# A change to a kernel

A Trainium2 kernel in raw Bass. Each change is traced through the code before it is run; then its result is given, and at the end why.

## The inputs

The reference program's inputs, by name, type and shape:

~~~text
L0_attn_x: float32 [16, 256, 128]
L0_attn_W_qkv: float32 [384, 128]
L0_attn_W_out: float32 [128, 128]
L0_ffn_centroids: float32 [16, 128]
L0_ffn_expert_biases: float32 [16]
L0_ffn_Wr: float32 [16, 128, 128]
L0_ffn_br: float32 [16, 128]
L0_ffn_Ws: float32 [2, 128, 128]
L0_ffn_bs: float32 [2, 128]
L1_attn_ln_gamma: float32 [128]
L1_attn_ln_beta: float32 [128]
L1_attn_w_qkv: float32 [128, 3072]
L1_attn_w_out: float32 [1024, 128]
L1_ffn_w1_w: float32 [512, 128]
L1_ffn_w1_s: float32 [512]
L1_ffn_w2_w: float32 [512, 128]
L1_ffn_w2_s: float32 [512]
L1_ffn_h1_w: float32 [512, 512]
L1_ffn_h1_s: float32 [512]
L1_ffn_h2_w: float32 [512, 512]
L1_ffn_h2_s: float32 [512]
L1_ffn_w3_w: float32 [128, 512]
L1_ffn_w3_s: float32 [128]
~~~

## The kernel

This version passes the check below. Parts that the changes do not touch are left out, as marked.

~~~python
import concourse.bass as bass
from concourse import mybir
from contextlib import ExitStack
def block_kernel(nc, x, w, const, out):
    F32 = mybir.dt.float32
    F32R = mybir.dt.float32r
    U32 = mybir.dt.uint32
    ALU = mybir.AluOpType
    ACT = mybir.ActivationFunctionType
    AX = mybir.AxisListType
    P = 128
    SEQS, LEN, E = x.shape
# ... lines 13 to 32 left out
    with ctx:
# ... lines 34 to 154 left out
        n_xnT = [None, *(sem(f"n_xnT{r}") for r in range(1, 5))]
        v_chain = [None, *(sem(f"v_chain{r}") for r in range(1, 5))]
        p_chain = [None, *(sem(f"p_chain{r}") for r in range(1, 5))]
        def reached(count):
            return max(count, 0) if isinstance(count, int) else count
        def at_most_all(count):
            return min(count, SEQS) if isinstance(count, int) else count
# ... lines 162 to 166 left out
        def i_is(i, *ns):
            return isinstance(i, int) and i in ns
# ... lines 169 to 245 left out
                    if final:
                        ins.then_inc(n_xn[r], 1)
                return piece
            pieces = [*with_aggregate(post_stats), post_apply]
            for k in range(PRE[r]):
                pieces += [*with_aggregate(pre_stats(k)), pre_apply(k)]
            return pieces
        def norm_marks(r):
            return T * ROUNDS[r] + (T if PRE[r] == 2 else 0)
        def rstd_pool(pool, r, i, k):
            wait_apart(pool, n_stats[r], i * ROUNDS[r] + k + 1, s_nhalf, 1)
            nc.gpsimd.tensor_scalar(ve[:, :], mv[:, :, 1], EPS, None, ALU.add).then_inc(p_chain[r], 1)
            pool.wait_ge(p_chain[r], i * ROUNDS[r] + k + 1)
            nc.gpsimd.tensor_tensor(rstd[:, :], ve[:, :], nhalf[:, 0:T], ALU.pow).then_inc(n_rstd[r], 1)
        def residual_pool(pool, r, i):
            pool.wait_ge(n_yn[r], i + 1)
            xs = seq_tiles(X, i)
            nc.gpsimd.tensor_tensor(xs, xs, yn[:, :, :], ALU.add).then_inc(n_x[r], 1)
        def norm_pool(pool, r, i, k):
            rstd_pool(pool, r, i, k)
            if k == 0 and POST[r]:
                residual_pool(pool, r, i)
        def norm_tensor(pe, r, i, NT=NT):
            pe.wait_ge(n_xn[r], i + 1)
            pe.wait_ge(n_xnT[r], reached(i))
            for t in range(T):
                ins = nc.tensor.transpose(NT[:, t * P:(t + 1) * P], xn[:, t, :], ident[:, :])
            ins.then_inc(n_tp[r], 1)
        def norm_scalar(act, r, i, NT=NT):
            act.wait_ge(n_tp[r], i + 1)
            if r == 2:
                ins = nc.scalar.activation(seq_cols(XnT, i), NT, ACT.Identity, bias=gb[:, 1:2], scale=gb[:, 0:1])
            else:
                ins = nc.scalar.activation(seq_cols(XnT, i), NT, ACT.Copy)
            ins.then_inc(n_xnT[r], 1)
        def pool_xT(pool, l, i, p):
            last_use, per_seq = ((a_v, 1), (b_sh, 1))[l]
            pool.wait_ge(last_use, reached(per_seq * (i - 1)))
            if l == MOE and i_is(i, 0, 1):
                pool.wait_ge(a_v, SEQS)
                pool.wait_ge(n_xnT[1], i + 1)
            nc.gpsimd.tensor_copy(xT[:, p, :], seq_cols(XnT, i)).then_inc(x_ready[l], 1)
        carve = carver(la_work, LA_WORK)
        VA, HW = LA_D + 1, 32
        neg = carve(BLK)
        ex = carve(BLK)
        qk = carve(2, BLK)
        qblk = carve(2, LA_PER_GROUP, LEN)
        va = carve(2, T, LA_HEADS * HW)
        at_all = carve(T * LA_GROUPS * LA_PER_GROUP * P)
        at = at_all.rearrange("p (t g j l) -> p t g j l", t=T, g=LA_GROUPS, j=LA_PER_GROUP)
        ktok = carve(P)
        state = carve(LA_HEADS, HW)
        den = carve(LA_HEADS)
        rden = carve(LA_HEADS)
        o = carve(T, E)
        oT = carve(LEN)
        nt = carve(BLK)
        QKB, TB, NB = bank[1], bank[2], bank[3]
        KTB = TB[:, 256:256 + P]
        STB = TB[:, 256:256 + LA_HEADS * VA].rearrange("p (h c) -> p h c", c=VA)
        SC = bank[4:8]
        NH = NB[:, :].rearrange("p (h c) -> p h c", c=HW)
        a_neg, a_exp, a_feat, a_qb, a_va = (
            sem(n) for n in ("a_neg", "a_exp", "a_feat", "a_qb", "a_va"))
        a_s, a_m, a_me, a_ma = (sem(n) for n in ("a_s", "a_m", "a_me", "a_ma"))
        a_kt, a_ktok, a_sg, a_state = (sem(n) for n in ("a_kt", "a_ktok", "a_sg", "a_state"))
        a_nd, a_nt, a_tn, a_den, a_rden, a_o, a_ot, a_oT = (
            sem(n) for n in ("a_nd", "a_nt", "a_tn", "a_den", "a_rden", "a_o", "a_ot", "a_oT"))
        G4 = LA_GROUPS
        GROUP_ROWS = LA_PER_GROUP * LA_D
        def tiles_done(i, t):
            return T * i + t + 1
        def la_qk_tensor(pe, i, p):
            pe.wait_ge(x_ready[LA], i + 1)
            pe.wait_ge(a_feat, reached(i))
            nc.tensor.matmul(QKB[:, 0:LEN], la_qkv[:, 0:E], xT[:, p, :], start=True, stop=True)
            nc.tensor.matmul(QKB[:, LEN:2 * LEN], la_qkv[:, E:2 * E], xT[:, p, :], start=True, stop=True)\
                .then_inc(a_qk, 1)
        def la_v_tensor(pe, i, p):
            pe.wait_ge(x_ready[LA], i + 1)
            pe.wait_ge(a_va, reached(i))
            pe.wait_ge(a_state, reached(i - 1))
            pe.wait_ge(n_xnT[1], reached(i - 3))
            for t in range(T):
                ins = nc.tensor.matmul(TB[:, t * E:(t + 1) * E], xT[:, p, t * P:(t + 1) * P],
                                       la_qkv[:, 2 * E:3 * E], start=True, stop=True)
            ins.then_inc(a_v, 1)
        def la_feat_vector(dve, i, p, part):
            if part == 0:
                dve.wait_ge(a_qk, i + 1)
                dve.wait_ge(a_exp, reached(i))
                nc.vector.tensor_scalar(neg, QKB[:, :], 0.0, None, ALU.min).then_inc(a_neg, 1)
            else:
                dve.wait_ge(a_exp, i + 1)
                dve.wait_ge(a_nd, reached(T * (i - 1)))
                nc.vector.scalar_tensor_tensor(qk[:, p, :], QKB[:, :], 0.0, ex, ALU.max, ALU.add)\
                    .then_inc(a_feat, 1)
        def la_exp_scalar(act, i):
            act.wait_ge(a_neg, i + 1)
            act.wait_ge(a_feat, reached(i))
            nc.scalar.activation(ex, neg, ACT.Exp).then_inc(a_exp, 1)
        def la_v_scalar(act, i, p):
            act.wait_ge(a_v, i + 1)
            act.wait_ge(a_nd, reached(T * (i - 1)))
            nc.scalar.activation(va[:, p, :, :].rearrange("p t (h c) -> p (t h) c", c=HW)[:, :, 0:LA_D],
                                 TB[:, 0:T * E].rearrange("p (a c) -> p a c", c=LA_D), ACT.Copy)\
                .then_inc(a_va, 1)
        def la_blocks_scalar(act, i, p):
            act.wait_ge(a_feat, i + 1)
            act.wait_ge(a_nd, reached(T * (i - 1)))
            for j in range(LA_PER_GROUP):
                ins = nc.scalar.activation(qblk[:, p, j, :], qk[:, p, 0:LEN], ACT.Copy, scale=hm[:, j:j + 1])
            ins.then_inc(a_qb, 1)
        def la_scores_tensor(pe, i, p, t):
            if t == 0:
                pe.wait_ge(a_qb, i + 1)
            pe.wait_ge(a_m, reached((G4 - 1) * (T * i + t)))
            pe.wait_ge(a_me, reached(T * i + t))
            for g in range(LA_GROUPS):
                rows = slice(g * GROUP_ROWS, (g + 1) * GROUP_ROWS)
                nc.tensor.matmul(SC[g][:, :], qk[rows, p, LEN + t * P:LEN + (t + 1) * P],
                                 qblk[rows, p, :, t * P:(t + 1) * P], start=True, stop=True).then_inc(a_s, 1)
        tri4 = tri[:, :].rearrange("p (o l) -> p o l", o=1).to_broadcast([P, LA_PER_GROUP, P])
        def la_mask_vector(dve, i, t, g):
            dve.wait_ge(a_s, G4 * (T * i + t) + g + 1)
            dve.wait_ge(a_nd, reached(tiles_done(i - 1, t)))
            nc.vector.tensor_tensor(at[:, t, g, :, :], SC[g][:, :].rearrange("p (j l) -> p j l", j=LA_PER_GROUP),
                                    tri4, ALU.mult).then_inc(a_m, 1)
        def la_mask_scalar(act, i, t):
            act.wait_ge(a_s, G4 * (T * i + t) + 1)
            act.wait_ge(a_nd, reached(tiles_done(i - 1, t)))
            nc.scalar.activation(at[:, t, 0, :, :], SC[0][:, :].rearrange("p (j l) -> p j l", j=LA_PER_GROUP), ACT.Copy)\
                .then_inc(a_me, 1)
        def la_mask_pool(pool, i, t):
            wait_apart(pool, a_me, tiles_done(i, t), s_nhalf, 1)
            nc.gpsimd.tensor_tensor(at[:, t, 0, :, :], at[:, t, 0, :, :], tri4, ALU.mult).then_inc(a_ma, 1)
        def la_ktok_tensor(pe, i, p):
            pe.wait_ge(a_va, at_most_all(i + 2))
            pe.wait_ge(a_oT, reached(i))
            pe.wait_ge(a_feat, i + 1)
            nc.tensor.transpose(KTB, qk[:, p, LEN:LEN + P], ident[:, :]).then_inc(a_kt, 1)
        def la_ktok_scalar(act, i):
            act.wait_ge(a_kt, i + 1)
            act.wait_ge(a_sg, reached(i))
            nc.scalar.activation(ktok, KTB, ACT.Copy).then_inc(a_ktok, 1)
        def la_state_tensor(pe, i, p):
            pe.wait_ge(a_ktok, i + 1)
            nc.tensor.matmul(STB, ktok, va[:, p, 0, :].rearrange("p (h c) -> p h c", c=HW)[:, :, 0:VA],
                             start=True, stop=True).then_inc(a_sg, 1)
        def la_state_vector(dve, i):
            dve.wait_ge(a_sg, i + 1)
            dve.wait_ge(a_nd, reached(T * i))
            nc.vector.tensor_tensor(state[:, :, 0:VA], STB, sm[:, :, :], ALU.mult).then_inc(a_state, 1)
        def la_sums_tensor(pe, i, p, t):
            pe.wait_ge(a_o, reached(T * i + t))
            pe.wait_ge(a_va, i + 1)
            if t == 1:
                pe.wait_ge(a_state, i + 1)
                for g in range(LA_GROUPS):
                    nc.tensor.matmul(NB[:, g * P:(g + 1) * P],
                                     state[:, G4 * g:G4 * (g + 1), :].rearrange("p h c -> p (h c)"),
                                     qk[:, p, P:2 * P], start=(g == 0), stop=False)
            pe.wait_ge(a_m, (G4 - 1) * tiles_done(i, t))
            pe.wait_ge(a_ma, tiles_done(i, t))
            for g in range(LA_GROUPS):
                for j in range(LA_PER_GROUP):
# ... lines 413 to 436 left out
        def la_turn_tensor(pe, i):
            pe.wait_ge(a_o, T * (i + 1))
            pe.wait_ge(a_va, at_most_all(i + 3))
# ... lines 440 to 446 left out
        def la_out_tensor(pe, i):
            pe.wait_ge(a_oT, i + 1)
            pe.wait_ge(n_yn[1], reached(i))
            for t in range(T):
                ins = nc.tensor.matmul(Yt[:, t, :], oT[:, t * P:(t + 1) * P], la_out[:, :], start=True, stop=True)
            ins.then_inc(y_ready[LA], 1)
# ... lines 453 to 501 left out
        LA_LAG, LA_TURN_LAG = 2, 3
# ... lines 503 to 691 left out
        def sa_input_pool(pool, i, p):
            pool.wait_ge(n_xnT[2], i + 1)
# ... lines 694 to 791 left out
        def sa_turn_tensor(pe, i, a, j):
            n = i * QUADS + a
            pe.wait_ge(c_pn if j == 0 else c_pna, n + 1 if j == 0 else (QUAD - 1) * n + j)
            more = not i_is(i, SEQS - 1)
            if j == 0:
                if more:
# ... lines 798 to 800 left out
            elif j == 1:
                if more:
# ... lines 803 to 807 left out
            else:
                if more:
# ... lines 810 to 924 left out
        def ffn_input_vector(dve, i):
            dve.wait_ge(n_xnT[3], i + 1)
# ... lines 927 to 984 left out
        def ffn_out_tensor(pe, i):
            pe.wait_ge(d_a2, 2 * (i + 1))
            pe.wait_ge(y_ready[FFN], reached(i))
            if i_is(i, 0):
                pe.wait_ge(n_xnT[3], SEQS)
# ... lines 990 to 1038 left out
        def _(pool):
# ... lines 1040 to 1078 left out
            for i in range(SEQS - LA_LAG, SEQS):
                for k in range(ROUNDS[1]):
                    norm_pool(pool, 1, i, k)
            for i in range(SEQS - LA_LAG, SEQS):
                ffn_excess_pool(pool, i, i % 2)
            pool.wait_ge(n_xnT[1], SEQS)
            moe_far_pool(pool, 0, FAR)
            def moe_step(i, p):
                lag = not i_is(i, 0)
                if lag:
                    rstd_pool(pool, 2, i - 1, 0)
                if not i_is(i, SEQS - 2, SEQS - 1):
                    pool_xT(pool, MOE, i + 2, p)
                if lag:
                    residual_pool(pool, 2, i - 1)
                    rstd_pool(pool, 2, i - 1, 1)
                moe_far_pool(pool, i, 4 + FAR)
                if lag:
                    rstd_pool(pool, 2, i - 1, 2)
                if not i_is(i, SEQS - 1):
                    moe_far_pool(pool, i + 1, FAR)
            over_sequences(pool, moe_step)
            sa_input_pool(pool, 0, 0)
            sa_input_pool(pool, 1, 1)
            for a, kind in FIRST_UNITS:
                if kind == "v":
                    continue
                sa_rope_pool(pool, 0, 0, a, kind)
                if (a, kind) in SA_FIRST_ROUNDS:
                    norm_pool(pool, 2, SEQS - 1, SA_FIRST_ROUNDS.index((a, kind)))
            def sa_step(i, p):
                more = not (i_is(i, SEQS - 1))
                for a in range(QUADS):
                    two = behind(i, 2)
                    if a == 0 and two is not None:
                        rstd_pool(pool, 3, two, 0)
                    if a == 1 and two is not None:
                        residual_pool(pool, 3, two)
                    if a == 2 and two is not None:
                        rstd_pool(pool, 3, two, 1)
                    if a == SA_INPUT_SLOT and not i_is(i, SEQS - 2, SEQS - 1):
                        sa_input_pool(pool, i + 2, p)
                    sa_norm_pool(pool, i, a, 0)
                    if more:
                        sa_rope_pool(pool, i + 1, 1 - p, a, "q")
                    if more:
                        sa_rope_pool(pool, i + 1, 1 - p, a, "k")
            over_sequences(pool, sa_step, 4)
            for i in (SEQS - 2, SEQS - 1):
                for k in range(ROUNDS[3]):
                    norm_pool(pool, 3, i, k)
            def ffn_step(i, p):
                if not (i_is(i, 0)):
                    norm_pool(pool, 4, i - 1, 0)
            over_sequences(pool, ffn_step)
            norm_pool(pool, 4, SEQS - 1, 0)
        @block.vector
        def _(dve):
            chains = [Chain(dve, v_chain[r], n) for r, n in enumerate(
                (norm_marks(0), norm_marks(1), norm_marks(2), norm_marks(3), norm_marks(4)))]
            def run_piece(r, pieces, k, i, p):
                ch = chains[r]
                if k == 0:
                    ch.begin(i)
                ch.i = i
                pieces[k](i, p)
                if k == len(pieces) - 1:
                    ch.end()
            nc.vector.memset(va.rearrange("p a t c -> p (a t c)"), 0.0).then_inc(s_va, 1)
            nc.vector.memset(state.rearrange("p h c -> p (h c)"), 0.0).then_inc(s_va, 1)
            dve.wait_ge(s_va, 2)
            nc.vector.memset(va.rearrange("p a t (h c) -> p (a t h) c", c=HW)[:, :, LA_D:VA], 1.0).then_inc(s_va, 1)
            first_stats_vector(dve, 0)
            for c in range(CHUNKS):
                if c < CHUNKS - 1:
                    first_stats_vector(dve, c + 1)
                first_apply_vector(dve, c)
            dve.wait_ge(s_const, 16 * 7)
            for part in range(2):
                la_feat_vector(dve, 0, 0, part)
# ... lines 1159 to 1164 stand in the diff
                if not i_is(i, 0, 1, 2):
                    run_piece(1, n1, 3, i - LA_TURN_LAG, 1 - p)
# ... lines 1167 to 1182 stand in the diff
                if not i_is(i, 0, 1):
                    run_piece(1, n1, 2, i - LA_LAG, p)
            over_sequences(dve, la_step, 4)
            rch = Chain(dve, b_rch, MOE_ROUTER_MARKS)
            rch.begin(0)
            dve.wait_ge(s_gp, 2)
            for part in range(MOE_EXP_PART):
                moe_router_vector(dve, rch, 0, 0, part)
            dve.wait_ge(s_w[MOE], 16 * 4)
            nc.vector.tensor_tensor(Wsh[:, :], WsT[:, 0, :], WsT[:, 1, :], ALU.add).then_inc(s_wsh, 1)
            dve.wait_ge(s_wsh, 1)
            dve.wait_ge(s_ident, 16)
            nc.vector.scalar_tensor_tensor(Wsh[:, :], Wsh[:, :], 0.5, ident[:, :], ALU.mult, ALU.add).then_inc(s_wsh, 1)
            la_step(SEQS, 0)
            run_piece(1, n1, 3, SEQS - 2, 0)
            for part in range(MOE_EXP_PART, MOE_ROUTER_PARTS):
                moe_router_vector(dve, rch, 0, 0, part)
            rch.end()
            for k in range(len(n1)):
                run_piece(1, n1, k, SEQS - 1, 1)
            moe_low_vector(dve, 0, 0)
            for k in range(FAR):
                moe_scaled_vector(dve, 0, k)
            rch.begin(1)
            for part in range(MOE_EXP_PART):
                moe_router_vector(dve, rch, 1, 1, part)
            n2 = norm_vector(dve, 2, chains[2], moe_y, XPAIRS, fine=True)
            def moe_step(i, p):
                for what, part in MOE_ORDER:
                    if what == "norm" and not i_is(i, 0):
                        run_piece(2, n2, part, i - 1, 1 - p)
                    if what == "early" and not i_is(i, SEQS - 2, SEQS - 1):
                        if part == 0:
                            rch.begin(i + 2)
                        rch.i = i + 2
                        moe_router_vector(dve, rch, i + 2, p, part)
                    if what == "late" and not i_is(i, SEQS - 1):
                        rch.i = i + 1
                        moe_router_vector(dve, rch, i + 1, 1 - p, part)
                    if what == "pair":
                        moe_scaled_vector(dve, i, part)
                    if what == "low" and not i_is(i, SEQS - 1):
                        moe_low_vector(dve, i + 1, 1 - p)
                    if what == "next" and not i_is(i, SEQS - 1):
                        moe_scaled_vector(dve, i + 1, part)
            over_sequences(dve, moe_step)
            for a, kind in FIRST_UNITS:
                if kind == "v":
                    continue
                for part in range(2):
                    sa_rope_vector(dve, 0, a, kind, first_bank(a, kind), part)
                if (a, kind) in SA_FIRST_PIECES:
                    k = SA_FIRST_PIECES.index((a, kind))
                    for piece in ((k // 2 * 3, k // 2 * 3 + 1) if k % 2 == 0 else (k // 2 * 3 + 2,)):
                        run_piece(2, n2, piece, SEQS - 1, 1)
            ffn_row_vector(dve)
            n3 = norm_vector(dve, 3, chains[3], lambda p: ysb, T)
            def sa_step(i, p):
                for a in range(QUADS):
                    last = before(i, p, a)
                    more = not i_is(i, SEQS - 1)
                    for j in range(2):
                        sa_max_vector(dve, i, a, j)
                    if last:
                        for j in range(2, 4):
                            sa_turn_vector(dve, last[0], last[2], j)
                    for j in range(2, 4):
                        sa_max_vector(dve, i, a, j)
                    sa_rec_vector(dve, i, a, 0)
                    if more:
                        for part in range(2):
                            sa_rope_vector(dve, i + 1, a, "q", UB_["q"], part)
                    sa_rec_vector(dve, i, a, 1)
                    if more:
                        for part in range(2):
                            sa_rope_vector(dve, i + 1, a, "k", UB_["k"], part)
                    elif a in EARLY_SLOTS:
                        ffn_weights_vector(dve, EARLY_SLOTS[a])
                    k, back = SA_PIECES[a]
                    of = behind(i, back)
                    if of is not None:
                        run_piece(3, n3, k, of, p if back == 2 else 1 - p)
            over_sequences(dve, sa_step, 4)
            for j in range(2, 4):
                sa_turn_vector(dve, SEQS - 1, QUADS - 1, j)
            for k in range(1, len(n3)):
                run_piece(3, n3, k, SEQS - 2, 0)
            nc.vector.tensor_scalar(s1h[:, :], fs[:, 0, :], 0.5, None, ALU.mult).then_inc(s_fs, 1)
            dve.wait_ge(s_fs, 1)
            nc.vector.tensor_tensor(s12[:, :], s1h[:, :], fs[:, 1, :], ALU.mult).then_inc(s_fs, 1)
            dve.wait_ge(s_fs, 2)
            ffn_input_vector(dve, 0)
            ffn_ternary_vector(dve)
            run_piece(3, n3, 0, SEQS - 1, 1)
            ffn_in_vector(dve, 0)
            run_piece(3, n3, 1, SEQS - 1, 1)
            ffn_weights_vector(dve, range(EARLY, EARLY + HID_T // 2))
            run_piece(3, n3, 2, SEQS - 1, 1)
            ffn_weights_vector(dve, range(EARLY + HID_T // 2, EARLY + HID_T))
            run_piece(3, n3, 3, SEQS - 1, 1)
            n4 = norm_vector(dve, 4, chains[4], lambda p: yf[:, p, :, :])
            def ffn_step(i, p):
                more, behind = not i_is(i, SEQS - 1), not i_is(i, 0)
                if more:
                    ffn_input_vector(dve, i + 1)
                for m in range(2):
                    dve.wait_ge(d_a1, 2 * i + m + 1)
                    if m == 0:
                        dve.wait_ge(d_m2, reached(2 * i))
                    ffn_split_vector(dve, i, m, f1, f1S, d_fhi, d_fs)
                if more:
                    ffn_in_vector(dve, i + 1)
                if behind:
                    ffn_out_vector(dve, i - 1, 1 - p)
                    run_piece(4, n4, 0, i - 1, 1 - p)
                    run_piece(4, n4, 1, i - 1, 1 - p)
            over_sequences(dve, ffn_step)
            ffn_out_vector(dve, SEQS - 1, 1)
            for k in range(len(n4)):
                run_piece(4, n4, k, SEQS - 1, 1)
        @block.scalar
        def _(act):
            for c in range(CHUNKS):
                first_turn_scalar(act, c)
            act.wait_ge(s_va, 3)
            la_exp_scalar(act, 0)
            la_v_scalar(act, 0, 0)
# ... lines 1310 to 1333 stand in the diff
            moe_router_scalar(act, 0, 0)
            la_step(SEQS, 0)
            norm_scalar(act, 1, SEQS - 2, TB[:, 0:LEN])
            moe_gates_scalar(act, 0, 0)
            norm_scalar(act, 1, SEQS - 1, TB[:, 0:LEN])
            act.wait_ge(s_w[SA], 16 * 4)
            moe_far_scalar(act, 0, FAR)
            moe_router_scalar(act, 1, 1)
            for i in range(SEQS - 2, SEQS):
                ffn_excess_scalar(act, i, i % 2)
            def moe_step(i, p):
                more = not i_is(i, SEQS - 1, SEQS)
                if not i_is(i, 0, 1):
                    norm_scalar(act, 2, i - 2)
                if more:
                    moe_gates_scalar(act, i + 1, 1 - p)
                if not i_is(i, SEQS):
                    moe_far_scalar(act, i, 4 + FAR)
                if not i_is(i, SEQS - 2, SEQS - 1, SEQS):
                    moe_router_scalar(act, i + 2, p)
                if more:
                    moe_far_scalar(act, i + 1, FAR)
            over_sequences(act, moe_step, 4)
            moe_step(SEQS, 0)
            for a in range(QUADS):
                sa_v_scalar(act, 0, 0, a, first_bank(a, "v"))
            norm_scalar(act, 2, SEQS - 1)
            def sa_step(i, p):
                for a in range(QUADS):
                    last = before(i, p, a)
                    for j in range(QUAD):
                        sa_exp_scalar(act, i, a, j)
                        if j == 1 and not i_is(i, SEQS - 1):
                            sa_v_scalar(act, i + 1, 1 - p, a, UB_["v"])
                    sa_norm_scalar(act, i, a, 1)
                    if a == SA_NT_SLOT and behind(i, 2) is not None:
                        norm_scalar(act, 3, i - 2, YB[:, 0:LEN])
                    for j in range(2, 4):
                        sa_norm_scalar(act, i, a, j)
                    if a in SA_Y_SLOTS and not i_is(i, 0):
                        sa_out_scalar(act, i - 1, SA_Y_SLOTS.index(a), YB)
                    for j in range(2):
                        sa_turn_scalar(act, i, a, j)
                    if last:
                        sa_pv_scalar(act, *last)
                    if i_is(i, SEQS - 1) and a in EARLY_SLOTS:
                        if a == 0:
                            act.wait_ge(s_w[FFN], 16 * 7)
                            act.wait_ge(c_junit, SEQS * UNITS_S)
                        ffn_weights_scalar(act, EARLY_SLOTS[a])
            over_sequences(act, sa_step, 4)
            sa_pv_scalar(act, SEQS - 1, 1, QUADS - 1)
            for t in range(T):
                sa_out_scalar(act, SEQS - 1, t, SB_[2 + t])
            norm_scalar(act, 3, SEQS - 2, SB_[0][:, 0:LEN])
            act.wait_ge(s_fs, 2)
            ffn_in_scalar(act, 0)
            ffn_weights_scalar(act, range(EARLY, EARLY + HID_T))
            def gelu(i, product, dst, written, done):
                for m in range(2):
                    act.wait_ge(written, 2 * i + m + 1)
                    for k in range(2):
                        ob = 2 * m + k
                        ins = nc.scalar.activation(dst[:, ob, :], HB[m][:, k * LEN:(k + 1) * LEN], ACT.Gelu,
                                                   scale=fs[:, 2 + product, ob:ob + 1])
                    ins.then_inc(done, 1)
            def ffn_step(i, p):
                act.wait_ge(d_fs, reached(2 * i))
                gelu(i, 0, f1, d_m1, d_a1)
                if not (i_is(i, SEQS - 1)):
                    ffn_in_scalar(act, i + 1)
                if i_is(i, 0):
                    norm_scalar(act, 3, SEQS - 1)
                act.wait_ge(d_y, reached(i))
                gelu(i, 1, f2, d_m2, d_a2)
            over_sequences(act, ffn_step)
        @block.tensor
        def _(pe):
            pe.wait_ge(s_ident, 16)
            for c in range(CHUNKS):
                first_turn_tensor(pe, c)
            pe.wait_ge(z_xnT, CHUNKS)
            pe.wait_ge(s_w[LA], 32)
            la_qk_tensor(pe, 0, 0)
            la_v_tensor(pe, 0, 0)
            la_qk_tensor(pe, 1, 1)
            def la_step(i, p):
# ... lines 1421 to 1451 stand in the diff
            moe_router_tensor(pe, 0, 0)
            la_step(SEQS, 0)
            la_out_tensor(pe, SEQS - 1)
            norm_tensor(pe, 1, SEQS - 2, TB)
            moe_gates_tensor(pe, 0, 0)
            norm_tensor(pe, 1, SEQS - 1, TB)
            pe.wait_ge(n_xnT[1], SEQS)
            pe.wait_ge(a_m, (G4 - 1) * T * SEQS)
            pe.wait_ge(a_me, T * SEQS)
            pe.wait_ge(a_o, T * SEQS)
            pe.wait_ge(n_yn[1], SEQS)
            pe.wait_ge(s_wsh, 2)
            pe.wait_ge(s_sel, 1)
            pe.wait_ge(s_brlo, 1)
            for k in range(4):
                moe_spread_tensor(pe, 0, 0, k)
            moe_router_tensor(pe, 1, 1)
            def moe_step(i, p):
                more = not i_is(i, SEQS - 1)
                moe_shared_tensor(pe, i, p)
                for k in range(XPAIRS):
                    moe_pair_tensor(pe, i, p, k)
                    if k < 4:
                        moe_spread_tensor(pe, i, p, k + 4)
                    elif more:
                        moe_spread_tensor(pe, i + 1, 1 - p, k - 4)
                    if k == 0 and not i_is(i, 0, 1):
                        norm_tensor(pe, 2, i - 2)
                    if k == 2 and more:
                        moe_gates_tensor(pe, i + 1, 1 - p)
                    if k == 4 and not i_is(i, SEQS - 2, SEQS - 1):
                        moe_router_tensor(pe, i + 2, p)
            over_sequences(pe, moe_step, 4)
            norm_tensor(pe, 2, SEQS - 2)
            pe.wait_ge(c_w, BLOCKS)
            for a, kind in FIRST_UNITS:
                sa_first_wait(pe, a, kind)
                for p in range(2):
                    if first_bank(a, kind) is YB_M[p]:
                        pe.wait_ge(n_yn[2], SEQS - 1 + p)
                sa_unit_tensor(pe, 0, 0, a, kind, first_bank(a, kind))
            norm_tensor(pe, 2, SEQS - 1)
            pe.wait_ge(c_jv, ROPES)
            pe.wait_ge(c_js, VS)
            pe.wait_ge(n_xnT[2], SEQS)
            def sa_step(i, p):
                for a in range(QUADS):
                    n = i * QUADS + a
                    last = before(i, p, a)
                    more = not i_is(i, SEQS - 1)
                    sa_scores_tensor(pe, i, p, a)
                    if last:
                        for j in range(2, 4):
                            sa_turn_tensor(pe, last[0], last[2], j)
                    if more:
                        pe.wait_ge(c_pta, reached(2 * n))
                        sa_unit_tensor(pe, i + 1, 1 - p, a, "v", UB_["v"])
                    if more:
                        pe.wait_ge(c_ptv, reached(2 * (n - 1) + 1))
                        sa_unit_tensor(pe, i + 1, 1 - p, a, "q", UB_["q"])
                        pe.wait_ge(c_ptv, reached(2 * (n - 1) + 2))
                        sa_unit_tensor(pe, i + 1, 1 - p, a, "k", UB_["k"])
                    if last:
                        for k in range(2):
                            sa_pv_tensor(pe, *last, k)
                    if a in SA_Y_SLOTS and not i_is(i, 0):
                        pe.wait_ge(c_exp, QUAD * n + 3)
                        sa_out_tensor(pe, i - 1, 1 - p, SA_Y_SLOTS.index(a), YB)
                    if a == SA_NT_SLOT and behind(i, 2) is not None:
                        pe.wait_ge(c_exp, QUAD * n + 3)
                        norm_tensor(pe, 3, i - 2, YB)
                    for j in range(2):
                        sa_turn_tensor(pe, i, a, j)
                    if a in SA_Y_SLOTS and not i_is(i, 0):
                        pe.wait_ge(y_ready[SA], T * (i - 1) + SA_Y_SLOTS.index(a) + 1)
                    if a == SA_NT_SLOT and behind(i, 2) is not None:
                        pe.wait_ge(n_xnT[3], i - 1)
            over_sequences(pe, sa_step, 4)
            for j in range(2, 4):
                sa_turn_tensor(pe, SEQS - 1, QUADS - 1, j)
# ... lines 1532 to 1539 left out
            pe.wait_ge(n_xnT[3], SEQS - 1)
# ... lines 1541 to 1631 left out
~~~

## The check

Each version is built for the chip and then run in the instruction-level simulator with its race detector on. The run must end, and the outputs must be finite and agree with the reference within bounds. A version can fail by a data race, a semaphore race, a deadlock, NaN or inf, wrong values, a read of memory that it has not written, or a refusal by the build. The simulator fills memory that was never written with NaN and refuses most reads of bytes that still belong to an earlier tile.

## Change 1, to the kernel above

~~~diff
--- before.py
+++ after.py
@@ -1159,6 +1159,8 @@
             n1 = norm_vector(dve, 1, chains[1], lambda p: Yt)
             def la_step(i, p):
                 more, live = not i_is(i, SEQS - 1, SEQS), not i_is(i, SEQS)
+                if more:
+                    la_feat_vector(dve, i + 1, 1 - p, 0)
                 if not i_is(i, 0):
                     la_state_vector(dve, i - 1)
                     la_divide_vector(dve, i - 1, 0)
@@ -1167,16 +1169,14 @@
                 if live:
                     for g in range(1, LA_GROUPS):
                         la_mask_vector(dve, i, 0, g)
+                if more:
+                    la_feat_vector(dve, i + 1, 1 - p, 1)
                 if not i_is(i, 0, 1):
                     run_piece(1, n1, 0, i - LA_LAG, p)
-                if more:
-                    la_feat_vector(dve, i + 1, 1 - p, 0)
                 if not i_is(i, 0):
                     la_divide_vector(dve, i - 1, 1)
                 if not i_is(i, 0, 1):
                     run_piece(1, n1, 1, i - LA_LAG, p)
-                if more:
-                    la_feat_vector(dve, i + 1, 1 - p, 1)
                 if live:
                     for g in range(1, LA_GROUPS):
                         la_mask_vector(dve, i, 1, g)
@@ -1310,24 +1310,25 @@
             la_blocks_scalar(act, 0, 0)
             def la_step(i, p):
                 more, live = not i_is(i, SEQS - 1, SEQS), not i_is(i, SEQS)
+                if more:
+                    la_exp_scalar(act, i + 1)
                 if live:
                     la_mask_scalar(act, i, 0)
+                if more:
+                    la_v_scalar(act, i + 1, 1 - p)
                 if not i_is(i, 0):
                     la_sums_scalar(act, i - 1, 1)
                 if not i_is(i, 0, 1, 2):
                     norm_scalar(act, 1, i - LA_TURN_LAG, TB[:, 0:LEN])
                 if more:
-                    la_v_scalar(act, i + 1, 1 - p)
-                    la_exp_scalar(act, i + 1)
+                    la_blocks_scalar(act, i + 1, 1 - p)
                 if live:
                     la_mask_scalar(act, i, 1)
                 if not i_is(i, 0):
                     la_turn_scalar(act, i - 1)
-                if more:
-                    la_blocks_scalar(act, i + 1, 1 - p)
                 if live:
+                    la_ktok_scalar(act, i)
                     la_sums_scalar(act, i, 0)
-                    la_ktok_scalar(act, i)
                 if not i_is(i, 0, 1, 2):
                     ffn_excess_scalar(act, i - LA_LAG - 1, 1 - p)
             over_sequences(act, la_step, 4)
@@ -1421,31 +1422,30 @@
                 more, live = not i_is(i, SEQS - 1, SEQS), not i_is(i, SEQS)
                 if live:
                     la_scores_tensor(pe, i, p, 0)
-                if not i_is(i, 0, 1):
-                    la_out_tensor(pe, i - 2)
+                if more:
+                    la_v_tensor(pe, i + 1, 1 - p)
                 if not i_is(i, 0):
                     la_sums_tensor(pe, i - 1, 1 - p, 1)
                 if not i_is(i, 0, 1, 2):
-                    pe.wait_ge(a_state, i)
+                    pe.wait_ge(a_va, at_most_all(i + 2))
                     norm_tensor(pe, 1, i - LA_TURN_LAG, TB)
-                if more:
-                    la_v_tensor(pe, i + 1, 1 - p)
+                if not i_is(i, 0, 1):
+                    la_out_tensor(pe, i - 2)
                 if not i_is(i, 0):
                     la_back_tensor(pe, i - 1, 1)
                 if live:
                     la_scores_tensor(pe, i, p, 1)
-                if i_is(i, SEQS - 1, SEQS):
-                    pe.wait_ge(n_xnT[1], i - LA_TURN_LAG + 1)
                 if not i_is(i, 0):
+                    pe.wait_ge(n_xnT[1], reached(i - LA_TURN_LAG + 1))
                     la_turn_tensor(pe, i - 1)
                 if live:
                     la_sums_tensor(pe, i, p, 0)
+                    la_ktok_tensor(pe, i, p)
                 if not i_is(i, SEQS - 2, SEQS - 1, SEQS):
                     la_qk_tensor(pe, i + 2, p)
                 if live:
-                    la_ktok_tensor(pe, i, p)
+                    la_state_tensor(pe, i, p)
                     la_back_tensor(pe, i, 0)
-                    la_state_tensor(pe, i, p)
             over_sequences(pe, la_step, 4)
             pe.wait_ge(s_w[MOE], 16 * 4)
             pe.wait_ge(a_feat, SEQS)
~~~

### Trace

1. Hunks in diff order:
- Vector `la_step`: `la_feat_vector(i + 1, .., 0)` moves to the top and part 1 to after the tile 0 masks. Touches QKB (bank 1), `neg`, `qk`, `a_neg`, `a_feat`.
- Scalar: exp(i+1) first, V copy(i+1) after mask 0, blocks(i+1) before mask 1, ktok before sums(i,0). Touches `ex`, `va`, `qblk`, TB (bank 2), `a_exp`, `a_va`, `a_qb`, `a_ktok`.
- Tensor: `la_v_tensor(i + 1)` moves ahead of sums(i-1,1) and ahead of `norm_tensor(1, i - 3, TB)`. The norm's guard changes from `a_state` to `a_va`. out(i-2) moves later. The `n_xnT[1]` wait before the turn covers every step from 1. ktok precedes qk(i+2), and state precedes back(i,0).

2. Vector, step 0. Part 0 of sequence 1 waits `a_qk` >= 2 and `a_exp` >= 1. The prologue issues `la_qk_tensor(pe, 1, 1)`, whose wait `a_feat` >= 1 is met by the Vector prologue. Part 1 waits `a_exp` >= 2, which exp(1) at the top of Scalar step 0 supplies after `a_neg` = 2. Can `neg` be overwritten early? `dve.wait_ge(a_exp, reached(i))` closes that. `ex` is closed by `act.wait_ge(a_feat, reached(i))`.

3. Scalar, step 0: V copy(1) waits `a_v` >= 2, from v(1) after scores(0,0); blocks(1) waits `a_feat` >= 2, from Vector part 1 after the tile 0 masks. ktok(0) on Tensor waits `a_va` >= 2 and `a_feat` >= 1, both available. No cycle appears among the printed lines of step 0.

4. Step 1: v(2) waits `a_va` >= 2 and `a_state` >= 1. State(0) was multiplied on Tensor in step 0, and Vector reaches `la_state_vector(0)` after part 0 of sequence 2. That part needs `a_qk` >= 3, from qk(2) in Tensor step 0, which needed `a_feat` >= 2. Then sums(0,1) follows v(2) and raises `a_nd`, while V copy(2) on Scalar waits `a_nd` >= T = 2. Tensor does not wait for that copy before sums(0,1) in step 1, so no cycle closes here. Step 2 repeats with counts one higher.

5. Bank 2 sharing: could v(i+1) write TB while Vector still reads STB? `pe.wait_ge(a_state, reached(i - 1))`, called with i+1, asks for i states, which closes it. V against the previous V copy is closed by the `a_va` wait. V against the norm read by Scalar rests on `pe.wait_ge(n_xnT[1], reached(i - 3))`. Since the move crosses the norm, that count needs to be followed by hand.

6. Called as `la_v_tensor(pe, i + 1, 1 - p)`, that wait is `n_xnT[1]` >= i - 2. For steps 0, 1 and 2 it is 0. At step 3, v(4) needs `n_xnT[1]` >= 1. Who increments it? Only `ins.then_inc(n_xnT[r], 1)` in `norm_scalar`. The first call with r = 1 is in Scalar step 3, for sequence 0, and it begins with `act.wait_ge(n_tp[1], 1)`. `n_tp[1]` is raised by `norm_tensor(pe, 1, 0, TB)`, the first of which is also in Tensor step 3, now after v(4).

7. Could another increment supply the count? Steps 3 to SEQS-1, then `la_step(SEQS, 0)`, SEQS-2 and SEQS-1 make exactly SEQS calls, matching `pool.wait_ge(n_xnT[1], SEQS)`. No spare increment exists. The old order issued norm(0) before v(4), so the same count was reachable; in the new order it is one too high. A middle trip agrees: step 5 wants 3, while norms through step 4 supply 2.

8. Does the Tensor queue rescue this? The Trainium skill gives matmuls program order; only weight loads are pulled ahead. The sequencer stays at the wait, so the transpose is never issued. Scalar in step 3 waits in V copy(4) for `a_v` >= 5, before reaching its norm, and is also stuck. The cycle is Tensor v(4) -> `n_xnT[1]` = 1 -> Scalar norm(0) -> `n_tp[1]` -> Tensor norm(0).

9. SEQS is in a part left out. v(4) exists only when step 3 has `more`, meaning SEQS >= 5. The nonzero count written into `la_v_tensor`, and a looped `la_step` with non-integer `i` handling, fit a larger SEQS.

10. Remaining places: the norm guard `a_va` >= i+2 protects TB from the V copy(i+1). The turn guard at step i asks for i - 2, supplied by the norm earlier in that step, so it is consistent. The bodies of sums, back and turn are partly left out.

11. The printed feature and TB accesses have waits in steps 0 to 2, and no earlier fault was found. The Tensor wait at step 3 cannot be met on any schedule when SEQS >= 5. The forecast is a deadlock, with Tensor at v(4) and the other engines stopping behind it.

Verdict before the run: it deadlocks (chance of passing: 4 in 100).

### Result

The version deadlocked.

~~~text
DeadlockException: Deadlock detected!
simulate(): machine quiescent with 20 timeline(s) still parked — deadlock:
  Core 0: PE waits for ACT, ACT waits for PE.
  The program has branches, so an instruction said to be still to come may never run.
  Core 0: PE is stuck at I-6921 (Matmult, kernel.py:331): n_xnT1 (Sem154) is 0 and must be >= 1. ACT I-4558 (Activation, kernel.py:279) would add 1, but comes 4 instructions after I-4552, whe
~~~

## Trying a fix

Step 6 found it: PE's I-6921 is v(4), wanting `n_xnT1` >= 1 while it is 0, and ACT's I-4558 is the norm copy that would add it; the message is cut at I-4552. The moved call needs a count one lower, `reached(i - 4)`.

~~~diff
--- before.py
+++ after.py
@@ -327,5 +327,5 @@
             pe.wait_ge(a_va, reached(i))
             pe.wait_ge(a_state, reached(i - 1))
-            pe.wait_ge(n_xnT[1], reached(i - 3))
+            pe.wait_ge(n_xnT[1], reached(i - 4))
             for t in range(T):
                 ins = nc.tensor.matmul(TB[:, t * E:(t + 1) * E], xT[:, p, t * P:(t + 1) * P],
~~~

In step i the wait becomes `n_xnT[1]` >= i - 3, which the norms through step i - 1 supply. It still covers every norm that wrote TB before v(i + 1); the norm of step i comes later, behind `a_va` >= i + 2. The last steps keep `a_state` through sums(i - 1, 1). The risk left is a second fault in the left-out bodies of back, turn or the Pool loop, which the deadlock would have hidden. Chance of passing: 88 in 100.

The patched version passed the check.

The pass confirms the cure: at step i the wait now asks for i - 3, which the norms queued before it supply. The turn guard of step i - 1, `reached(i - LA_TURN_LAG + 1)`, already asked for that count on the same queue, so the patched wait adds no order and gives up none of the change. No other printed place needs mending. No run tested the other hunks alone, and the patched version was not run on a chip.

## Why change 1 failed

The rule comes from the code: an in-order queue cannot wait on a count that depends on its own later instruction. Before the change, the norm of the step was queued ahead of the V matmuls, so the count was reachable, and the wait made Scalar finish reading that norm's TB before V overwrote it.

A chip would hang too: these are real semaphore waits, and the Trainium skill lets only weight loads be pulled ahead on TensorE.

The trace in hindsight. Steps 6 to 8 decided it, and they hold. Step 9 is wrong that SEQS is in a part left out: `SEQS, LEN, E = x.shape` is printed. Its inference that SEQS is at least 5 is settled by the result, since the first V call that wants a count of 1 is v(4). Step 4's claim that sums raises `a_nd` rests on left-out lines, and its closing "counts one higher" is wrong for `a_nd`: the V copy's count `T * (i - 1)` rises by T = 2 per step. The message shows that Scalar waits for Tensor but not on which semaphore, so its stop in V copy(4) is likely rather than named. The failing version did not get past step 3; the patched version ran to the end, so no second fault showed behind the deadlock.

To carry over. When a helper call moves ahead of another on the same queue, recount the waits inside the helper for the first trip with a nonzero count, and check that no increment which that count needs depends on work now queued behind it.
